# A change to a kernel

A Trainium2 kernel in raw Bass. Each change is traced through the code before it is run; then its result is given, and at the end why.

## The inputs

From the reference program:

~~~python
kernel_name = 'mk_adj_preln_d1_adj_r2_6f37b6'
_drawn_inputs = setup_inputs
def setup_inputs(seed: int=0):
    np.random.seed(seed)
    _w = jnp.asarray
    def _rec_inputs():
        import jax
        import jax.numpy as jnp
        _gk = jax.random.key(seed)
        x = -0.0005207 + 1.001 * jax.random.normal(jax.random.fold_in(_gk, 1), (4096, 128), jnp.float32)
        _a = jax.random.bernoulli(jax.random.fold_in(_gk, 2), 0.000976562, (4096, 4096))
        _a = jnp.logical_or(_a, jnp.swapaxes(_a, -1, -2))
        _a = jnp.logical_or(_a, jnp.eye(4096, dtype=bool))
        _af = _a.astype(jnp.float32)
        _af = _af * jax.random.uniform(jax.random.fold_in(_gk, 3), (4096, 4096), jnp.float32, 0.05, 1)
        adj = _af
        return (x, adj)
    x, adj = _rec_inputs()
    def _L0_gnn_setup():
        import jax, jax.numpy as jnp
        import numpy as np
        D_IN = 128
        D_ATTN = 64
        STEPS = 2
        TOP_P = 0.9
        TAU = 1.0
        LN_EPS = 1e-05
        N_NODES = 4096
        def _top_p_attention(X, W1, W2, W3):
            q = X @ W1.T @ W2.T
            k = X @ W3.T
            logits = q @ k.T / TAU
            probs = jax.nn.softmax(logits, axis=-1)
            idx = jnp.argsort(-probs, axis=-1)
            sp = jnp.take_along_axis(probs, idx, axis=-1)
            cs = jnp.cumsum(sp, axis=-1)
            keep_sorted = cs - sp < TOP_P
            rows = jnp.arange(probs.shape[0])[:, None]
            mask = jnp.zeros(probs.shape, dtype=bool).at[rows, idx].set(keep_sorted)
            A = probs * mask
            return A / jnp.maximum(A.sum(-1, keepdims=True), 1e-12)
        key = jax.random.key(seed)
        ks = jax.random.split(key, 8)
        N, d, da, steps = (N_NODES, D_IN, D_ATTN, STEPS)
        X = jax.random.normal(ks[0], (N, d), dtype=jnp.float32)
        S = jax.random.uniform(ks[1], (N, N), dtype=jnp.float32)
        W1 = jax.random.normal(ks[2], (da, d), dtype=jnp.float32) / np.sqrt(d)
        W2 = jax.random.normal(ks[3], (da, da), dtype=jnp.float32) / np.sqrt(da)
        W3 = jax.random.normal(ks[4], (da, d), dtype=jnp.float32) / np.sqrt(d)
        U1 = jax.random.normal(ks[5], (steps, d, d), dtype=jnp.float32) / np.sqrt(d)
        U2 = jax.random.normal(ks[6], (steps, d, d), dtype=jnp.float32) / np.sqrt(d)
        ln_g = jnp.ones((d,), dtype=jnp.float32)
        ln_b = jnp.zeros((d,), dtype=jnp.float32)
        return {'X': X, 'S': S, 'W1': W1, 'W2': W2, 'W3': W3, 'U1': U1, 'U2': U2, 'ln_g': ln_g, 'ln_b': ln_b}
    _L0_gnn_all = _L0_gnn_setup()
    _L0_gnn_in = {k: v for k, v in _L0_gnn_all.items() if k in ('W1', 'W2', 'W3', 'U1', 'U2', 'ln_g', 'ln_b')}
    del _L0_gnn_all
    return {'x': x, 'adj': adj, 'L0_gnn_W1': _L0_gnn_in['W1'], 'L0_gnn_W2': _L0_gnn_in['W2'], 'L0_gnn_W3': _L0_gnn_in['W3'], 'L0_gnn_U1': _L0_gnn_in['U1'], 'L0_gnn_U2': _L0_gnn_in['U2'], 'L0_gnn_ln_g': _L0_gnn_in['ln_g'], 'L0_gnn_ln_b': _L0_gnn_in['ln_b']}
def setup_inputs(seed=0):
    import zlib
    import numpy as np
    out = dict(_drawn_inputs(seed))
    spreads = {'L0_gnn_ln_g': (1.0, 0.2), 'L0_gnn_ln_b': (0.0, 0.1)}
    factors = {}
    for name, (base, spread) in spreads.items():
        noise = np.random.default_rng([zlib.crc32(name.encode()), seed]).standard_normal(out[name].shape)
        drawn = base * np.exp(spread * noise) if base else spread * noise
        out[name] = jnp.asarray(drawn.astype(out[name].dtype))
    for name, factor in factors.items():
        out[name] = (out[name] * factor).astype(out[name].dtype)
    return out
~~~

## The kernel

This version passes the check below. Parts that the changes do not touch are left out, as marked.

~~~python
import concourse.bass as bass
from concourse import mybir
from contextlib import ExitStack
def top_p_graph_mix(nc, x, adj_t, w1_t, w2_tt, w3_tt, u_t, gain, shift, ident_d, out, xf_rows):
    f32, f16, bf16, i32 = mybir.dt.float32, mybir.dt.float16, mybir.dt.bfloat16, mybir.dt.int32
    ALU, ACT, AX = mybir.AluOpType, mybir.ActivationFunctionType, mybir.AxisListType
    P = 128
    N, D = x.shape
    T = N // P
    PAIRS = T // 2
    GROUPS = T // 4
    STEPS = 2
    DE = D + 2
    CH = 1024
    NCH = N // CH
    SJ = 4
    NSC = T // 2 // SJ
    SEG = 256
    NSEG = N // SEG
    ROUNDS = 6
    NTOP = 8 * ROUNDS
    KQ = 10.0
    SHIFT = 13.0
    QS = 256.0
    LS = 1.0 / (QS * QS)
    TAIL = 0.1
    Z10 = 1.2815516
    B10 = 1.7549833
    LN_EPS = 1e-5
    LNR = 2.0 ** -8
    EPS_COLLAPSE = 1.0 + 2.0 ** -22
    with ExitStack() as ctx:
        def sb(name, shape, dt=f32):
            return ctx.enter_context(nc.sbuf_tensor(name, shape, dt))
        def sem(name):
            return ctx.enter_context(nc.semaphore(name))
        e = [[sb(f"e{k}{v}", [P, N]) for v in range(2)] for k in range(2)]
        pm = [sb(f"pm{v}", [P, N]) for v in range(2)]
        hE = sb("hE", [P, T * DE])
        xaE = sb("xaE", [P, T * DE])
        xf = sb("xf", [P, T * D])
        q16 = sb("q16", [P, N], f16)
        k_hi = sb("k_hi", [P, N], f16)
        k_lo = sb("k_lo", [P, N], f16)
        junk = sb("junk", [P, N], bf16)
        s_ring = [sb(f"s_ring{i}", [P, SJ * 512]) for i in range(2)]
        pt = [sb(f"pt{i}", [P, 512]) for i in range(2)]
        out_t = sb("out_t", [P, 512])
        q1s = out_t[0:64, :]
        ident = sb("ident", [P, P])
        ones = sb("ones", [P, NTOP])
        w1 = sb("w1", [P, 64])
        w2 = sb("w2", [64, P])
        w3 = sb("w3", [P, P])
        zf = sb("zf", [P, 512])
        qhi = zf[:].bitcast(f16)[:, 0:512]
        rinv = sb("rinv", [P, T])
        rs = sb("rs", [P, 8])
        mu_row = sb("mu_row", [P, T])
        ks = sb("ks", [P, 1])
# ... lines 61 to 75 left out
        lg = [ctx.enter_context(nc.psum_tensor(f"lg{i}", [P, CH], f32)) for i in range(2)]
        aux = [ctx.enter_context(nc.psum_tensor(f"aux{i}", [P, 512], f32)) for i in range(2)]
        sacc = ctx.enter_context(nc.psum_tensor("sacc", [P, 512], f32))
        pv = ctx.enter_context(nc.psum_tensor("pv", [P, 512], f32))
        RS = 264
        ld_x, ld_w = sem("ld_x"), sem("ld_w")
        consts = sem("consts")
        ln_a, ln_b, ln_c, ln_d = sem("ln_centred"), sem("ln_squares"), sem("ln_var"), sem("ln_rstd")
        h_ready = sem("h_ready")
        su_xt, su_xts, su_q1, su_q1s = sem("su_xt"), sem("su_xts"), sem("su_q1"), sem("su_q1s")
        su_qk, su_split, su_ks, su_mu, su_done = (sem("su_qk"), sem("su_split"), sem("su_ks"),
                                                  sem("su_mu"), sem("su_done"))
        s_loaded = [sem(f"s_loaded{i}") for i in range(2)]
        s_used = [sem(f"s_used{i}") for i in range(2)]
        l_ready, l_evac, neg_ready = sem("l_ready"), sem("l_evac"), sem("neg_ready")
        act_step, pool_t = sem("act_step"), sem("pool_t")
        masked, aux_ready, pt_ready, pt_used = sem("masked"), sem("aux_ready"), sem("pt_ready"), sem("pt_used")
        pv_read = sem("pv_read")
        s_evac, st_ready, s_scaled = sem("s_evac"), sem("st_ready"), sem("s_scaled")
        zf_stored = sem("zf_stored")
        ld_f, fin_tr, fin_ts, fin_z, fin_h, fin_out, stored, fin_free = (sem("ld_f"), sem("fin_tr"), sem("fin_ts"),
                                                               sem("fin_z"), sem("fin_h"), sem("fin_out"), sem("stored"), sem("fin_free"))
        def row_tile(buf, t, w=D):
            return buf[:, bass.ds(t * DE, w)]
        srcE = [hE, xaE]
        src_f = [hE, xf]
        fw = [DE, D]
        fin_src = e[0][1]
        x_fin = e[0][0]
        h2 = e[1][0]
        sq = e[1][1]
        FT = [pm[0][:, 512 * a:512 * (a + 1)] for a in range(4)]
        gsb, bsb = pm[1][:, 0:D], pm[1][:, D:2 * D]
        us = [pm[1][:, D * (2 + a):D * (3 + a)] for a in range(4)]
        def by_tile(buf, n=T, w=D):
            return buf.rearrange("p (t d) -> p t d", d=w)
        block = ctx.enter_context(nc.Block())
        @block.sync
        def _(sp):
            sp.dma_start(by_tile(e[0][0][:]), x.rearrange("(t p) d -> p t d", p=P)).then_inc(ld_x, 16)
            for dst, src in ((w1, w1_t), (w2, w2_tt), (w3, w3_tt), (ident, ident_d)):
                sp.dma_start(dst[:], src).then_inc(ld_w, 16)
            for s in range(STEPS):
                def blocks(g, first=False):
                    for c in range(2 * NSC):
                        i = c % 2
                        if not (first and c < 2):
                            sp.wait_ge(s_used[i], (s * GROUPS + g) * NSC + c // 2)
                        sp.dma_start(s_ring[i][:], adj_t[bass.ds(g, 1), c].rearrange("g p n -> (g p) n")
                                     ).then_inc(s_loaded[i], 16)
                blocks(0, s == 0)
                with sp.Fori(1, GROUPS) as g:
                    blocks(g)
            sp.wait_ge(fin_h, 1)
            sp.wait_ge(zf_stored, 16 * GROUPS)
            sp.dma_start(by_tile(x_fin[:]), x.rearrange("(t p) d -> p t d", p=P)).then_inc(ld_f, 16)
            sp.dma_start(fin_src[:].rearrange("p (g n) -> p g n", n=4 * D), xf_rows.rearrange("g p n -> p g n")).then_inc(ld_f, 16)
            for a in range(4):
                sp.dma_start(us[a], u_t[a]).then_inc(ld_f, 16)
            sp.dma_start(gsb, gain).then_inc(ld_f, 16)
            sp.dma_start(bsb, shift).then_inc(ld_f, 16)
            sp.wait_ge(fin_out, 1)
            sp.dma_start(out.rearrange("(t p) d -> p t d", p=P), by_tile(h2[:])).then_inc(stored, 16)
            sp.wait_ge(stored, 16)
        @block.gpsimd
        def _(pool):
            def op(ins):
                pool.drain()
            g_ = nc.gpsimd
            tt, ts = g_.tensor_tensor, g_.tensor_scalar
            for c, val in enumerate((0.5, 2.718281828459045, -1.0, -0.5, 1.0 / N, LNR, -LNR, float(N))):
                g_.memset(cst[:, 2 * c:2 * c + 2], val)
            pool.drain()
            HALF, EULER, NEG1, NEGH, R_N, POSR, NEGR, NUM = (cst[:, 2 * c:2 * c + 2] for c in range(8))
            def rstd(n):
                pool.wait_ge(ln_c, n + 1)
                v = st32[:, 2 * T:3 * T]
                op(ts(v, v, 1.0 / D, LN_EPS, ALU.mult, ALU.add))
                tt(v, v, NEGH[:, 0:1].broadcast_to([P, T]), ALU.pow).then_inc(ln_d, 1)
            def pair(s, pr, k):
                gp = s * PAIRS + pr
                m = {n: t_[:] for n, t_ in stat[k].items()}
                z, d, t0, t1, t2, q, a, b, c = (m[n] for n in ("z", "d", "t0", "t1", "t2", "q", "a", "b", "c"))
                def clip(o, src, lo, hi):
                    for v in range(2):
                        c_ = slice(v, v + 1)
                        ts(o[:, c_], src[:, c_], lo[:, c_], hi if isinstance(hi, float) else hi[:, c_], ALU.max, ALU.min)
                    pool.drain()
                pool.wait_ge(act_step, 4 * gp + 1)
                op(tt(a, z, R_N, ALU.mult))
                op(tt(b, a, NEGR, ALU.pow))
# ... lines 167 to 184 left out
                op(tt(q, q, m["pw"], ALU.mult))
                pool.wait_ge(act_step, 4 * gp + 2)
                op(tt(b, m["g0"], NUM, ALU.add))
                op(tt(b, b, t0, ALU.mult))
# ... lines 189 to 202 left out
                def before_count(ta, tb):
                    op(tt(m["w"], ta, tb, ALU.add))
                    op(ts(m["w"], m["w"], 0.25, None, ALU.mult))
                    op(tt(b, tb, ta, ALU.subtract))
                    op(ts(m["bh"], b, 0.5, None, ALU.mult))
                    op(ts(m["kq"], q, KQ, None, ALU.mult))
                    op(tt(b, b, b, ALU.mult))
                    op(tt(c, q, q, ALU.mult))
                    op(tt(m["bb"], b, c, ALU.add))
                    op(tt(m["it"], tb, NEG1, ALU.pow))
                    op(ts(b, tb, 0.6, None, ALU.mult))
                    op(ts(c, tb, 1.6, None, ALU.mult))
# ... lines 215 to 228 left out
                before_count(t0, t1)
                pool.wait_ge(act_step, 4 * gp + 3)
                secant(t1, t2, m["l0"], m["l1"], m["g0"], m["g1"])
                ts(m["nt"], t2, -1.0, None, ALU.mult).then_inc(pool_t, 1)
                op(ts(q, q, KQ, None, ALU.mult))
                before_count(t1, t2)
                pool.wait_ge(act_step, 4 * gp + 4)
                secant(t2, t0, m["l1"], m["l0"], m["g1"], m["g2"])
                op(ts(a, q, SHIFT, None, ALU.mult))
                op(tt(a, a, t0, ALU.add))
                op(ts(b, m["g2"], 40.0 - N, 2.0, ALU.is_le, ALU.mult))
                ts(q, q, KQ, None, ALU.mult)
                for v in range(2):
                    last = ts(m["hi"][:, v:v + 1], a[:, v:v + 1], b[:, v:v + 1], None, ALU.max)
                last.then_inc(pool_t, 1)
            rstd(0)
            for s in range(STEPS):
                def group(g):
                    for u in range(2):
                        pair(s, 2 * g + u, u)
                def store(g):
                    pool.wait_ge(s_scaled, GROUPS + g + 1)
                    pool.dma_start(xf_rows[bass.ds(g, 1)].rearrange("g p n -> (g p) n"), zf[:]).then_inc(zf_stored, 16)
                if s == 0:
                    with pool.Fori(0, GROUPS) as g:
                        group(g)
                else:
                    group(0)
                    with pool.Fori(1, GROUPS) as g:
                        pair(s, 2 * g, 0)
                        store(g - 1)
                        pair(s, 2 * g + 1, 1)
                    store(GROUPS - 1)
            rstd(1)
            rstd(2)
        @block.scalar
        def _(act):
            a_ = nc.scalar.activation
            def squares(n, dst, src):
                act.wait_ge(ln_a, n + 1)
                a_(dst, src, ACT.Square).then_inc(ln_b, 1)
            def setup(s):
                for c in range(N // 512):
                    i = 8 * s + c
                    act.wait_ge(su_xt, i + 1)
                    if c >= 2:
                        act.wait_ge(su_qk, i - 1)
                    a_(pt[c % 2][:], aux[c % 2][:], ACT.Copy).then_inc(su_xts, 1)
                    act.wait_ge(su_q1, i + 1)
                    a_(q1s, sacc[0:64, :], ACT.Copy).then_inc(su_q1s, 1)
            def propagated(s, g):
                act.wait_ge(s_used[1], (s * GROUPS + g + 1) * NSC)
                a_(out_t[:], sacc[:], ACT.Copy).then_inc(s_evac, 1)
            def exp(s, pr, k, v):
                gp = s * PAIRS + pr
                m = stat[k]
                if v == 0:
                    act.wait_ge(neg_ready, gp + 1)
                last = a_(e[k][v][:], e[k][v][:], ACT.Exp, bias=m["negm"][:, v:v + 1], scale=LS,
                          accum_out=m["z"][:, v:v + 1])
                if v == 1:
                    last.then_inc(act_step, 1)
            def probe(s, pr, k, n, name, v, first=False, last=False):
                act.drain()
                if first:
                    act.wait_ge(pool_t, 4 * (s * PAIRS + pr) + n + 1)
                m = stat[k]
                i = a_(junk[:], e[k][v][:], ACT.Relu if name == "f" else ACT.Sign,
                       bias=m["nt"][:, v:v + 1], accum_out=m[name][:, v:v + 1])
                if last:
                    i.then_inc(act_step, 1)
            def transposed(s, pr, lo, hi):
                gp = s * PAIRS + pr
                for i in range(lo, hi):
                    idx = 16 * gp + i
                    act.wait_ge(aux_ready, idx + 1)
                    if s > 0 or i >= 2 or not isinstance(pr, int) or pr > 0:
                        act.wait_ge(pt_used, idx - 1)
                    a_(pt[i % 2][:], aux[i % 2][:], ACT.Copy).then_inc(pt_ready, 1)
            EARLY = 4
            def phase(s, p, k, before, after, group_end=None):
                exp(s, p, k, 0)
                if before:
                    transposed(s, p - 2, EARLY, EARLY + 3)
                exp(s, p, k, 1)
                if before:
                    transposed(s, p - 2, EARLY + 3, 16)
                probe(s, p, k, 0, "f", 0, first=True)
                probe(s, p, k, 0, "f", 1)
                probe(s, p, k, 0, "g0", 0)
                probe(s, p, k, 0, "g0", 1, last=True)
                probe(s, p, k, 1, "g1", 0, first=True)
                probe(s, p, k, 1, "g1", 1, last=True)
                if group_end is not None:
                    propagated(s, group_end)
                probe(s, p, k, 2, "g2", 0, first=True)
                if after:
                    transposed(s, p - 1, 0, EARLY // 2)
                probe(s, p, k, 2, "g2", 1, last=True)
                if after:
                    transposed(s, p - 1, EARLY // 2, EARLY)
            squares(0, pm[0][:], e[0][0][:])
            for s in range(STEPS):
                setup(s)
                phase(s, 0, 0, False, False)
                phase(s, 1, 1, False, True)
                with act.Fori(1, GROUPS) as g:
                    phase(s, 2 * g, 0, True, True, group_end=g - 1)
                    phase(s, 2 * g + 1, 1, True, True)
                transposed(s, PAIRS - 2, EARLY, 16)
                propagated(s, GROUPS - 1)
                transposed(s, PAIRS - 1, 0, 16)
            squares(1, sq[:], h2[:])
            for g in range(GROUPS):
                for a in range(4):
                    i = 4 * g + a
                    act.wait_ge(fin_tr, i + 1)
                    if g > 0 and a == 0:
                        act.wait_ge(fin_z, g)
                    a_(FT[a], aux[a % 2][:], ACT.Copy).then_inc(fin_ts, 1)
            squares(2, sq[:], h2[:])
        @block.vector
        def _(dve):
            v_ = nc.vector
            B = "p t d -> p t d"
            def op(ins):
                dve.drain()
            def ln_centre(n, buf, w_out=None):
                b3 = by_tile(buf)
                mean = st32[:, 0:T]
                op(v_.tensor_reduce(mean, b3, AX.X, ALU.add))
                op(v_.tensor_scalar(mean, mean, 1.0 / D, None, ALU.mult))
                v_.tensor_tensor(b3, b3, mean.unsqueeze(2).broadcast_to([P, T, D]), ALU.subtract).then_inc(ln_a, 1)
            def ln_var(n, sqb):
                dve.wait_ge(ln_b, n + 1)
                v_.tensor_reduce(st32[:, 2 * T:3 * T], by_tile(sqb), AX.X, ALU.add).then_inc(ln_c, 1)
                dve.wait_ge(ln_d, n + 1)
            rstd_b = st32[:, 2 * T:3 * T].unsqueeze(2).broadcast_to([P, T, D])
            def relu_rows(dst3, src):
                v_.scalar_tensor_tensor(dst3, by_tile(src), 0.0, rstd_b, ALU.max, ALU.mult).then_inc(h_ready, 1)
            def split(s):
                for c in range(N // 512):
# ... lines 371 to 378 left out
                    v_.scalar_tensor_tensor(k_lo[:, cols], kp, QS, k_hi[:, cols], ALU.mult, ALU.subtract
                                            ).then_inc(su_split, 1)
                    dve.drain()
                op(v_.tensor_reduce(ks[:], k_hi[:], AX.X, ALU.add))
                v_.tensor_scalar(ks16[:], ks[:], 1.0 / N, None, ALU.mult).then_inc(su_ks, 1)
                dve.wait_ge(su_mu, s + 1)
                v_.tensor_scalar(mu_row[:], sacc[:, 0:T], LS, None, ALU.mult).then_inc(su_done, 1)
                dve.drain()
            def evacuate(s, pr, k):
                gp = s * PAIRS + pr
                for v in range(2):
                    for c in range(NCH):
                        i = v * NCH + c
                        dve.wait_ge(l_ready, 2 * NCH * gp + i + 1)
                        v_.tensor_scalar(e[k][v][:, CH * c:CH * (c + 1)], lg[i % 2][:], 1.0, None, ALU.mult, ALU.max,
                                         accum_out=mx[:, i:i + 1]).then_inc(l_evac, 1)
# ... lines 395 to 397 left out
                op(v_.tensor_scalar(m["negm"][:], sm[:, 60:62], -LS, None, ALU.mult))
                v_.tensor_tensor(m["mu"][:], mu_row[:, bass.ds(2 * pr, 2)], m["negm"][:], ALU.add).then_inc(neg_ready, 1)
                dve.drain()
            LH, V8, TC, OK, DONE, TS, LOB, HIB, HI, A1, A2, A3, PAR = (sm[:, 2 * i:2 * i + 2] for i in range(13))
            def window_masks(k):
                for v in range(2):
                    v_.scalar_tensor_tensor(pm[v][:], e[k][v][:], HI[:, v:v + 1], e[k][v][:], ALU.is_lt, ALU.mult,
                                            accum_out=LH[:, v:v + 1])
                dve.drain()
# ... lines 407 to 435 left out
            def open_rows(reg):
                op(v_.tensor_tensor(A2, DONE[:, 0:1].broadcast_to([P, 2]), DONE, ALU.mult))
                op(v_.tensor_scalar(flag[:, 0:1], A2[:, 1:2], 0.5, None, ALU.is_lt))
                op(v_.transpose(flag_t[:], flag[:]))
                op(v_.tensor_reduce(flag_t[:, 0:1], flag_t[:, 0:32], AX.X, ALU.max))
                for q in range(1, 4):
                    v_.tensor_copy(flag_t[0:1, q:q + 1], flag_t[32 * q:32 * q + 1, 0:1])
                dve.drain()
                op(v_.tensor_reduce(flag_i[0:1, 0:1], flag_t[0:1, 0:4], AX.X, ALU.max))
                dve.load(reg, flag_i[0:1, 0:1])
            def retry(k, reg):
# ... lines 447 to 454 left out
                op(v_.tensor_tensor(LOB, LOB, A1, ALU.max))
                op(v_.reciprocal(A1, HI))
                op(v_.tensor_tensor(A2, d, LH, ALU.subtract))
                op(v_.tensor_tensor(A1, A1, A2, ALU.mult))
# ... lines 459 to 481 left out
            def settle():
                op(v_.tensor_scalar(A1, DONE, -1.0, 1.0, ALU.mult, ALU.add))
                op(v_.tensor_tensor(A1, A1, OK, ALU.mult))
                op(v_.tensor_tensor(A2, A1, TC, ALU.mult))
                op(v_.tensor_tensor(TS, TS, A2, ALU.add))
                op(v_.tensor_tensor(DONE, DONE, A1, ALU.add))
            def attended(s, pr, u):
                gp = s * PAIRS + pr
                dve.wait_ge(pt_used, 16 * gp + 16)
                dst = xaE if s == 0 else hE
                for v in range(2):
                    v_.reciprocal(sm[:, 40 + v:41 + v], pv[:, DE * v + D:DE * v + D + 1])
                if s == 0:
                    if u == 0:
                        v_.tensor_scalar(rs[:, 0:4], pv[:, RS:RS + 4], 1.0, None, ALU.add)
                    else:
                        v_.tensor_tensor(rs[:, 4:8], rs[:, 0:4], pv[:, RS:RS + 4], ALU.add)
                dve.drain()
                if s == 0 and u == 1:
                    v_.reciprocal(rinv[:, bass.ds((pr - 1) * 2, 4)], rs[:, 4:8])
                for v in range(2):
                    last = v_.tensor_scalar(row_tile(dst, 2 * pr + v), pv[:, DE * v:DE * v + D], sm[:, 40 + v:41 + v],
                                            None, ALU.mult)
                last.then_inc(pv_read, 1)
                dve.drain()
            def scaled(s, g):
                dve.wait_ge(st_ready, s * GROUPS + g + 1)
                w = fw[s]
                prev = src_f[s][:, bass.ds(g * (4 * w), 4 * w)].rearrange("p (t d) -> p t d", d=w)[:, :, 0:D]
                if s == 1:
                    if not isinstance(g, int) or g > 0:
                        dve.wait_ge(zf_stored, 16 * g)
                dst = xf[:, bass.ds(g * (4 * D), 4 * D)] if s == 0 else zf[:]
                z3 = by_tile(sacc[:], 4)
                t3 = by_tile(zf[:], 4)
                op(v_.tensor_tensor(t3, z3, prev, ALU.add))
                v_.tensor_tensor(by_tile(dst, 4), t3, rinv[:, bass.ds(g * 4, 4)].unsqueeze(2).broadcast_to([P, 4, D]),
                                 ALU.mult).then_inc(s_scaled, 1)
                dve.drain()
            def finish(s, pr, k, reg, between):
                gp = s * PAIRS + pr
                m = stat[k]
                dve.wait_ge(pool_t, 4 * gp + 4)
                v_.tensor_copy(HI, m["hi"][:])
                v_.memset(DONE, 0.0)
# ... lines 527 to 529 left out
                v_.memset(HIB, 2.5)
                dve.drain()
                if s > 0 or not isinstance(pr, int) or pr > 0:
                    dve.wait_ge(aux_ready, 16 * gp)
                window_masks(k)
                between()
                window_search(k)
                settle()
                open_rows(reg)
                with dve.While(lambda: dve.snap(reg) > 0):
                    retry(k, reg)
                for v in range(2):
                    v_.scalar_tensor_tensor(pm[v][:], e[k][v][:], TS[:, v:v + 1], e[k][v][:], ALU.is_ge, ALU.mult
                                            ).then_inc(masked, 1)
                dve.drain()
            reg = dve.alloc_register("open_rows")
            v_.memset(flag[:], 0.0)
            v_.memset(ones[:], 1.0)
            for buf in (hE, xaE):
                last = v_.memset(by_tile(buf[:], T, DE)[:, :, D:DE], 1.0)
            last.then_inc(consts, 1)
            dve.wait_ge(ld_x, 16)
            ln_centre(0, e[0][0][:])
            ln_var(0, pm[0][:])
            relu_rows(by_tile(hE[:], T, DE)[:, :, 0:D], e[0][0][:])
            dve.drain()
            for s in range(STEPS):
                split(s)
                evacuate(s, 0, 0)
                evacuate(s, 1, 1)
                def group(g, first=False, last=False):
                    for u in range(2):
                        pr = 2 * g + u
                        def between():
                            if not (first and u == 0):
                                attended(s, pr - 1, 1 - u)
                            if u == 0 and not first:
                                scaled(s, g - 1)
                        finish(s, pr, u, reg, between)
                        if not last:
                            evacuate(s, pr + 2, u)
# ... lines 571 to 581 left out
            dve.wait_ge(ln_b, 2)
            v_.tensor_reduce(st32[:, 2 * T:3 * T], by_tile(sq[:]), AX.X, ALU.add).then_inc(ln_c, 1)
            dve.wait_ge(ln_d, 2)
            op(v_.scalar_tensor_tensor(by_tile(h2[:]), by_tile(h2[:]), 0.0, rstd_b, ALU.max, ALU.mult))
# ... lines 586 to 591 left out
            dve.wait_ge(ln_b, 3)
            v_.tensor_reduce(st32[:, 2 * T:3 * T], by_tile(sq[:]), AX.X, ALU.add).then_inc(ln_c, 1)
            dve.wait_ge(ln_d, 3)
            op(v_.tensor_tensor(by_tile(h2[:]), by_tile(h2[:]), rstd_b, ALU.mult))
# ... lines 596 to 599 left out
        def _(pe):
            mm, tr = nc.tensor.matmul, nc.tensor.transpose
            def setup(s):
                if s == 0:
                    pe.wait_ge(ld_w, 64)
                    pe.wait_ge(consts, 1)
                    pe.wait_ge(h_ready, 1)
                else:
                    pe.wait_ge(pv_read, PAIRS)
                    pe.wait_ge(s_scaled, GROUPS)
                for c in range(N // 512):
                    i = 8 * s + c
                    if c >= 2:
                        pe.wait_ge(su_xts, i - 1)
                    for m in range(4):
                        last = tr(aux[c % 2][:, P * m:P * (m + 1)], row_tile(srcE[s], 4 * c + m), ident[:])
                    last.then_inc(su_xt, 1)
                    pe.wait_ge(su_xts, i + 1)
                    if i > 0:
                        pe.wait_ge(su_q1s, i)
                    mm(sacc[0:64, :], w1[:], pt[c % 2][:], start=True, stop=True).then_inc(su_q1, 1)
                    pe.wait_ge(su_q1s, i + 1)
                    if c >= 2:
                        pe.wait_ge(su_split, i - 1)
                    mm(lg[c % 2][:, 0:512], w2[:], q1s, start=True, stop=True)
                    mm(lg[c % 2][:, 512:1024], w3[:], pt[c % 2][:], start=True, stop=True).then_inc(su_qk, 1)
                pe.wait_ge(su_ks, s + 1)
                for t in range(T):
                    last = mm(sacc[:, t:t + 1], q16[:, P * t:P * (t + 1)], ks16[:], start=True, stop=True)
                last.then_inc(su_mu, 1)
                pe.wait_ge(su_done, s + 1)
            def logits(s, pr, i):
                v, c = divmod(i, NCH)
                idx = 2 * NCH * (s * PAIRS + pr) + i
                if s > 0 or i >= 2 or not isinstance(pr, int) or pr > 0:
                    pe.wait_ge(l_evac, idx - 1)
                q = q16[:, bass.ds((2 * pr + v) * P, P)]
                for h in range(2):
                    o = lg[i % 2][:, 512 * h:512 * (h + 1)]
                    cols = slice(CH * c + 512 * h, CH * c + 512 * (h + 1))
                    mm(o, q, k_hi[:, cols], start=True, stop=False)
                    last = mm(o, q, k_lo[:, cols], start=False, stop=True)
                last.then_inc(l_ready, 1)
            def propagate(s, g, u):
                if u == 0 and (not isinstance(g, int) or g > 0):
                    pe.wait_ge(s_scaled, s * GROUPS + g)
                for c in range(NSC):
                    cc = NSC * u + c
                    i = cc % 2
                    pe.wait_ge(s_loaded[i], 16 * ((s * GROUPS + g) * NSC + cc // 2 + 1))
                    for j in range(SJ):
                        n = cc * SJ + j
                        last = mm(sacc[:], src_f[s][:, n * fw[s]:n * fw[s] + D], s_ring[i][:, 512 * j:512 * (j + 1)],
                                  start=n == 0, stop=n == T - 1)
                        if s == 0:
                            for m in range(4):
                                last = mm(pv[:, RS + m:RS + m + 1], s_ring[i][:, 512 * j + P * m:512 * j + P * (m + 1)],
                                          ones[:, 0:1], start=c == 0 and j == 0 and m == 0,
                                          stop=c == NSC - 1 and j == SJ - 1, skip_group_check=True)
                    last.then_inc(s_used[i], 1)
            def attend(s, pr, v, q):
                idx = 16 * (s * PAIRS + pr) + 8 * v + q
                pe.wait_ge(pt_ready, idx + 1)
                for j in range(4):
                    t = 4 * q + j
                    last = mm(pv[:, DE * v:DE * v + D + 1], pt[q % 2][:, P * j:P * (j + 1)],
                              row_tile(srcE[s], t, D + 1), start=t == 0, stop=t == T - 1)
                last.then_inc(pt_used, 1)
            def iteration(s, g, u, last_group=False):
                pr = 2 * g + u
                gp = s * PAIRS + pr
                started = s > 0 or u > 0 or not isinstance(g, int) or g > 0
                if not last_group:
                    logits(s, pr + 2, 0)
                    logits(s, pr + 2, 1)
                if s == 0 and started:
                    pe.wait_ge(pv_read, gp)
                propagate(s, g, u)
                if s > 0:
                    pe.wait_ge(pv_read, gp)
                for n in range(16):
                    v, q = divmod(n, 8)
                    if q == 0:
                        pe.wait_ge(masked, 2 * gp + v + 1)
                    if started or n >= 2:
                        pe.wait_ge(pt_ready, 16 * gp + n - 1)
                    for m in range(4):
                        t = 4 * q + m
                        last = tr(aux[q % 2][:, P * m:P * (m + 1)], pm[v][:, P * t:P * (t + 1)], ident[:])
                    last.then_inc(aux_ready, 1)
                    if n in (3, 4, 5) and not last_group:
                        logits(s, pr + 2, 2 * n - 4)
                        logits(s, pr + 2, 2 * n - 3)
                    if n > 0:
                        attend(s, pr, *divmod(n - 1, 8))
                attend(s, pr, 1, 7)
                if u == 1:
                    pe.wait_ge(s_evac, s * GROUPS + g + 1)
                    for m in range(4):
                        last = tr(sacc[:, P * m:P * (m + 1)], out_t[:, P * m:P * (m + 1)], ident[:])
                    last.then_inc(st_ready, 1)
            for s in range(STEPS):
                setup(s)
                for pr in range(2):
                    for i in range(2 * NCH):
                        logits(s, pr, i)
                for u in range(2):
                    iteration(s, 0, u)
                with pe.Fori(1, GROUPS - 1) as g:
                    for u in range(2):
                        iteration(s, g, u)
                for u in range(2):
                    iteration(s, GROUPS - 1, u, last_group=True)
            pe.wait_ge(ld_f, 16 * 8)
            rows = ((xf, D), (xaE, DE), (fin_src, D), (hE, DE))
            for g in range(GROUPS):
                for a, (src, w) in enumerate(rows):
                    i = 4 * g + a
                    if i >= 2:
                        pe.wait_ge(fin_ts, i - 1)
                    for m in range(4):
                        t = 4 * g + m
                        last = tr(aux[a % 2][:, P * m:P * (m + 1)], src[:, w * t:w * t + D], ident[:])
                    last.then_inc(fin_tr, 1)
                pe.wait_ge(fin_ts, 4 * g + 4)
                if g >= 2:
                    pe.wait_ge(fin_free, g - 1)
                for m in range(4):
                    for a in range(4):
                        last = mm(lg[g % 2][:, P * m:P * (m + 1)], FT[a][:, P * m:P * (m + 1)], us[a],
                                  start=a == 0, stop=a == 3)
                last.then_inc(fin_z, 1)
    return nc
_IN = ["x", "adj_t", "w1_t", "w2_tt", "w3_tt", "u_t", "gain", "shift", "ident"]
def kernel(x, adj, L0_gnn_W1, L0_gnn_W2, L0_gnn_W3, L0_gnn_U1, L0_gnn_U2, L0_gnn_ln_g, L0_gnn_ln_b):
    import numpy as np
    import concourse.bacc as bacc
    from concourse import mybir
    from concourse.bass_utils import run_bass_kernel_spmd
# ... lines 739 to 751 left out
    args = [nc.dram_tensor(f"in_{k}", arrays[k].shape, mybir.dt.from_np(arrays[k].dtype), kind="ExternalInput").ap()
            for k in _IN]
    out = nc.dram_tensor("out_0", x.shape, mybir.dt.float32, kind="ExternalOutput").ap()
    rows = nc.dram_tensor("xf_rows", (n // 512, 128, 512), mybir.dt.float32, kind="Internal").ap()
# ... lines 756 to 759 left out
~~~

## The check

Each version is built for the chip and then run in the instruction-level simulator with its race detector on. The run must end, and the outputs must be finite and agree with the reference within bounds. A version can fail by a data race, a semaphore race, a deadlock, NaN or inf, wrong values, a read of memory that it has not written, or a refusal by the build. The simulator fills memory that was never written with NaN and refuses most reads of bytes that still belong to an earlier tile. The race detector takes semaphore waits and drains, with what follows from them, as order. Queue order serves between TensorE's matmuls and transposes, except in the row-tile case below; on another engine it does not order a compute instruction's write after an earlier compute instruction's read, whatever the distance. It also counts as data races, when nothing orders them, two engines on one PSUM bank and 32-partition quadrant, reads included; two matmuls from different row tiles of one tiling mode into one bank and quadrant; and two Pool instructions in which different Q7 cores both read or both write the same 16 partitions, the cores being counted from each operand's start partition. A wait on an engine's compute instruction covers its earlier compute instructions. Most reads of SBUF or PSUM bytes last written under another tensor's name are refused, padding included.

## Change 1, to the kernel above

~~~diff
--- before.py
+++ after.py
@@ -91,7 +91,7 @@
         act_step, pool_t = sem("act_step"), sem("pool_t")
         masked, aux_ready, pt_ready, pt_used = sem("masked"), sem("aux_ready"), sem("pt_ready"), sem("pt_used")
         pv_read = sem("pv_read")
-        s_evac, st_ready, s_scaled = sem("s_evac"), sem("st_ready"), sem("s_scaled")
+        s_scaled = sem("s_scaled")
         zf_stored = sem("zf_stored")
         ld_f, fin_tr, fin_ts, fin_z, fin_h, fin_out, stored, fin_free = (sem("ld_f"), sem("fin_tr"), sem("fin_ts"),
                                                                sem("fin_z"), sem("fin_h"), sem("fin_out"), sem("stored"), sem("fin_free"))
@@ -107,6 +107,8 @@
         FT = [pm[0][:, 512 * a:512 * (a + 1)] for a in range(4)]
         gsb, bsb = pm[1][:, 0:D], pm[1][:, D:2 * D]
         us = [pm[1][:, D * (2 + a):D * (3 + a)] for a in range(4)]
+        def prop(m, w=D):
+            return sacc[:, DE * m:DE * m + w] if m < 3 else pv[:, RS:RS + w]
         def by_tile(buf, n=T, w=D):
             return buf.rearrange("p (t d) -> p t d", d=w)
         block = ctx.enter_context(nc.Block())
@@ -116,9 +118,14 @@
             for dst, src in ((w1, w1_t), (w2, w2_tt), (w3, w3_tt), (ident, ident_d)):
                 sp.dma_start(dst[:], src).then_inc(ld_w, 16)
             for s in range(STEPS):
+                def store(g):
+                    sp.wait_ge(s_scaled, GROUPS + g + 1)
+                    sp.dma_start(xf_rows[bass.ds(g, 1)].rearrange("g p n -> (g p) n"), zf[:]).then_inc(zf_stored, 16)
                 def blocks(g, first=False):
                     for c in range(2 * NSC):
                         i = c % 2
+                        if c == 2 and s == 1 and not (isinstance(g, int) and g == 0):
+                            store(g - 1)
                         if not (first and c < 2):
                             sp.wait_ge(s_used[i], (s * GROUPS + g) * NSC + c // 2)
                         sp.dma_start(s_ring[i][:], adj_t[bass.ds(g, 1), c].rearrange("g p n -> (g p) n")
@@ -126,6 +133,8 @@
                 blocks(0, s == 0)
                 with sp.Fori(1, GROUPS) as g:
                     blocks(g)
+                if s == 1:
+                    store(GROUPS - 1)
             sp.wait_ge(fin_h, 1)
             sp.wait_ge(zf_stored, 16 * GROUPS)
             sp.dma_start(by_tile(x_fin[:]), x.rearrange("(t p) d -> p t d", p=P)).then_inc(ld_f, 16)
@@ -246,19 +255,8 @@
                 def group(g):
                     for u in range(2):
                         pair(s, 2 * g + u, u)
-                def store(g):
-                    pool.wait_ge(s_scaled, GROUPS + g + 1)
-                    pool.dma_start(xf_rows[bass.ds(g, 1)].rearrange("g p n -> (g p) n"), zf[:]).then_inc(zf_stored, 16)
-                if s == 0:
-                    with pool.Fori(0, GROUPS) as g:
-                        group(g)
-                else:
-                    group(0)
-                    with pool.Fori(1, GROUPS) as g:
-                        pair(s, 2 * g, 0)
-                        store(g - 1)
-                        pair(s, 2 * g + 1, 1)
-                    store(GROUPS - 1)
+                with pool.Fori(0, GROUPS) as g:
+                    group(g)
             rstd(1)
             rstd(2)
         @block.scalar
@@ -276,9 +274,6 @@
                     a_(pt[c % 2][:], aux[c % 2][:], ACT.Copy).then_inc(su_xts, 1)
                     act.wait_ge(su_q1, i + 1)
                     a_(q1s, sacc[0:64, :], ACT.Copy).then_inc(su_q1s, 1)
-            def propagated(s, g):
-                act.wait_ge(s_used[1], (s * GROUPS + g + 1) * NSC)
-                a_(out_t[:], sacc[:], ACT.Copy).then_inc(s_evac, 1)
             def exp(s, pr, k, v):
                 gp = s * PAIRS + pr
                 m = stat[k]
@@ -306,7 +301,7 @@
                         act.wait_ge(pt_used, idx - 1)
                     a_(pt[i % 2][:], aux[i % 2][:], ACT.Copy).then_inc(pt_ready, 1)
             EARLY = 4
-            def phase(s, p, k, before, after, group_end=None):
+            def phase(s, p, k, before, after):
                 exp(s, p, k, 0)
                 if before:
                     transposed(s, p - 2, EARLY, EARLY + 3)
@@ -319,8 +314,6 @@
                 probe(s, p, k, 0, "g0", 1, last=True)
                 probe(s, p, k, 1, "g1", 0, first=True)
                 probe(s, p, k, 1, "g1", 1, last=True)
-                if group_end is not None:
-                    propagated(s, group_end)
                 probe(s, p, k, 2, "g2", 0, first=True)
                 if after:
                     transposed(s, p - 1, 0, EARLY // 2)
@@ -333,10 +326,9 @@
                 phase(s, 0, 0, False, False)
                 phase(s, 1, 1, False, True)
                 with act.Fori(1, GROUPS) as g:
-                    phase(s, 2 * g, 0, True, True, group_end=g - 1)
+                    phase(s, 2 * g, 0, True, True)
                     phase(s, 2 * g + 1, 1, True, True)
                 transposed(s, PAIRS - 2, EARLY, 16)
-                propagated(s, GROUPS - 1)
                 transposed(s, PAIRS - 1, 0, 16)
             squares(1, sq[:], h2[:])
             for g in range(GROUPS):
@@ -491,30 +483,30 @@
                 dst = xaE if s == 0 else hE
                 for v in range(2):
                     v_.reciprocal(sm[:, 40 + v:41 + v], pv[:, DE * v + D:DE * v + D + 1])
-                if s == 0:
-                    if u == 0:
-                        v_.tensor_scalar(rs[:, 0:4], pv[:, RS:RS + 4], 1.0, None, ALU.add)
-                    else:
-                        v_.tensor_tensor(rs[:, 4:8], rs[:, 0:4], pv[:, RS:RS + 4], ALU.add)
-                dve.drain()
-                if s == 0 and u == 1:
-                    v_.reciprocal(rinv[:, bass.ds((pr - 1) * 2, 4)], rs[:, 4:8])
+                dve.drain()
                 for v in range(2):
                     last = v_.tensor_scalar(row_tile(dst, 2 * pr + v), pv[:, DE * v:DE * v + D], sm[:, 40 + v:41 + v],
                                             None, ALU.mult)
                 last.then_inc(pv_read, 1)
                 dve.drain()
             def scaled(s, g):
-                dve.wait_ge(st_ready, s * GROUPS + g + 1)
+                dve.wait_ge(s_used[1], (s * GROUPS + g + 1) * NSC)
                 w = fw[s]
                 prev = src_f[s][:, bass.ds(g * (4 * w), 4 * w)].rearrange("p (t d) -> p t d", d=w)[:, :, 0:D]
-                if s == 1:
+                dst = xf[:, bass.ds(g * (4 * D), 4 * D)] if s == 0 else zf[:]
+                z3 = sacc[:, 0:3 * DE].rearrange("p (t d) -> p t d", d=DE)
+                t3 = by_tile(zf[:], 4)
+                if s == 0:
+                    v_.tensor_scalar(rs[:, 0:3], z3[:, :, D], 1.0, None, ALU.add)
+                    v_.tensor_scalar(rs[:, 3:4], pv[:, RS + D:RS + D + 1], 1.0, None, ALU.add)
+                else:
                     if not isinstance(g, int) or g > 0:
                         dve.wait_ge(zf_stored, 16 * g)
-                dst = xf[:, bass.ds(g * (4 * D), 4 * D)] if s == 0 else zf[:]
-                z3 = by_tile(sacc[:], 4)
-                t3 = by_tile(zf[:], 4)
-                op(v_.tensor_tensor(t3, z3, prev, ALU.add))
+                v_.tensor_tensor(t3[:, 0:3, :], z3[:, :, 0:D], prev[:, 0:3, :], ALU.add)
+                v_.tensor_tensor(t3[:, 3, :], prop(3), prev[:, 3, :], ALU.add)
+                dve.drain()
+                if s == 0:
+                    op(v_.reciprocal(rinv[:, bass.ds(g * 4, 4)], rs[:, 0:4]))
                 v_.tensor_tensor(by_tile(dst, 4), t3, rinv[:, bass.ds(g * 4, 4)].unsqueeze(2).broadcast_to([P, 4, D]),
                                  ALU.mult).then_inc(s_scaled, 1)
                 dve.drain()
@@ -643,19 +635,17 @@
             def propagate(s, g, u):
                 if u == 0 and (not isinstance(g, int) or g > 0):
                     pe.wait_ge(s_scaled, s * GROUPS + g)
+                w = D + 1 if s == 0 else D
                 for c in range(NSC):
                     cc = NSC * u + c
                     i = cc % 2
                     pe.wait_ge(s_loaded[i], 16 * ((s * GROUPS + g) * NSC + cc // 2 + 1))
                     for j in range(SJ):
                         n = cc * SJ + j
-                        last = mm(sacc[:], src_f[s][:, n * fw[s]:n * fw[s] + D], s_ring[i][:, 512 * j:512 * (j + 1)],
-                                  start=n == 0, stop=n == T - 1)
-                        if s == 0:
-                            for m in range(4):
-                                last = mm(pv[:, RS + m:RS + m + 1], s_ring[i][:, 512 * j + P * m:512 * j + P * (m + 1)],
-                                          ones[:, 0:1], start=c == 0 and j == 0 and m == 0,
-                                          stop=c == NSC - 1 and j == SJ - 1, skip_group_check=True)
+                        for m in range(4):
+                            last = mm(prop(m, w), s_ring[i][:, 512 * j + P * m:512 * j + P * (m + 1)],
+                                      src_f[s][:, n * fw[s]:n * fw[s] + w],
+                                      start=n == 0, stop=n == T - 1, skip_group_check=True)
                     last.then_inc(s_used[i], 1)
             def attend(s, pr, v, q):
                 idx = 16 * (s * PAIRS + pr) + 8 * v + q
@@ -687,17 +677,12 @@
                         t = 4 * q + m
                         last = tr(aux[q % 2][:, P * m:P * (m + 1)], pm[v][:, P * t:P * (t + 1)], ident[:])
                     last.then_inc(aux_ready, 1)
-                    if n in (3, 4, 5) and not last_group:
-                        logits(s, pr + 2, 2 * n - 4)
-                        logits(s, pr + 2, 2 * n - 3)
+                    if n in (1, 2, 3) and not last_group:
+                        logits(s, pr + 2, 2 * n)
+                        logits(s, pr + 2, 2 * n + 1)
                     if n > 0:
                         attend(s, pr, *divmod(n - 1, 8))
                 attend(s, pr, 1, 7)
-                if u == 1:
-                    pe.wait_ge(s_evac, s * GROUPS + g + 1)
-                    for m in range(4):
-                        last = tr(sacc[:, P * m:P * (m + 1)], out_t[:, P * m:P * (m + 1)], ident[:])
-                    last.then_inc(st_ready, 1)
             for s in range(STEPS):
                 setup(s)
                 for pr in range(2):
~~~

### Trace

1. Hunks in order.
- Semaphores `s_evac` and `st_ready` go; `s_scaled` stays.
- New `prop(m, w)`: m = 0..2 gives `sacc` columns 130m..130m+w, m = 3 gives `pv` columns 264..264+w.
- SP gains `store(g)`: waits `s_scaled`, stores `zf`, increments `zf_stored`. It is called at c == 2 of each later step-1 group and after the loop.
- Pool loses `store`; all its groups run in one loop.
- ACT loses `propagated`, the copy of `sacc` to `out_t`.
- `attended` loses the row-sum work. `scaled` now waits on `s_used[1]`, reads `sacc` and `pv` directly, and forms `rs` and `rinv`.
- `propagate` swaps operands: adjacency is stationary, features are moving, four outputs per n, w = 129 in step 0 and 128 in step 1.
- `iteration` moves the logits from n = 3, 4, 5 to n = 1, 2, 3 and drops the transposes back into `sacc`.

2. Removed waits. The printed users of `s_evac` were PE's wait and ACT's increment; those of `st_ready` were PE's increment and DVE's wait. All four are gone. `out_t` remains as `q1s`. No printed orphan is left.

3. Operands. T = 32, GROUPS = 8, PAIRS = 16, NSC = 4, DE = 130. The stationary slice is [128,128], the moving slice [128,129] or [128,128]. `prop(2,129)` ends at column 389 and `prop(3,129)` at 393, both within 512. In step 0, column D of each `hE` tile is 1.0 from the memset loop whose last memset increments `consts`, so column 128 of each output is a row sum. `z3` spans 0:390, but only columns 0:D and D are read, which step 0 writes. DVE's adds take one PSUM input and one SBUF input, which is legal.

4. SP store: can it hang? For g = 1 in step 1, blocks c = 0 and 1 wait for `s_used` of the previous group, then `store(0)` waits `s_scaled` >= 9. `scaled(1,0)` waits `s_used[1]` >= (8+1)*4 = 36, which PE's group 0 reaches, and for g = 0 its `zf_stored` wait is for 0, met at once. `scaled(1,1)` needs `zf_stored` >= 16, which `store(0)` supplies. The last store needs 16, reached by group 7's scaling, whose call is in lines left out. No cycle shows in the printed lines.

5. Logits at n = 1..3: i = 2..7. At i = 2 the wait is `l_evac` >= 8(gp+2)+1, one chunk of pair pr+2. DVE evacuates that after `finish(pr)`, which has already given the two `masked` increments PE needs; `evacuate` shows no wait on later transposes. At n = 3 the preceding attends have needed pt copies 0 and 1 only, and ACT issues copies 0..3 early, in phase pr+1. All of pair pr+2's logits therefore precede the copies ACT makes during phase pr+2. No deadlock.

6. DVE reads of `sacc` and `pv` in `scaled`. `s_used[1]` >= (s*8+g+1)*4 is the increment of cc = 7 of the group, the last matmul over n = 28..31 and all m. TensorE completes in order, so the earlier ones are covered. The next writer of `sacc` is `propagate` with u = 0, which waits `s_scaled` >= s*8+g for the group before. This part is ordered.

7. Question: do the four accumulations keep their bits? At n = 0 the code issues m = 0, 1, 2 into `sacc`, each with `start=n == 0` true. The Trainium skill's PSUM page states that a first matmul clears the written bits of the whole 2 KiB bank on the quadrants it writes, leaving data alone. M = 128 covers all quadrants.
- m = 0 sets columns 0..128.
- m = 1 clears those and sets 130..258.
- m = 2 clears both and sets 260..388.
At n = 1, m = 0 and m = 1 have `start` false on clear bits, so they overwrite. The n = 0 term is lost for two of every four row tiles. `skip_group_check=True` does not change the flags.

8. The m = 3 output sits in `pv` beside the attention sums. For u = 0, n = 0..15 accumulate; then `attend` issues matmuls with `start=t == 0` at v = 0 and v = 1 into the same bank, clearing the bits of 264..392. At u = 1, n = 16 has `start` false and overwrites, so the first half of the sum is lost. The old code restarted its row sums per u and added the halves in `rs`; that addition is removed. Values are finite but wrong.

9. Question: is PE's new write to `pv` in step 1 ordered after DVE's reads in `attended`? The unchanged lines are `if s == 0 and started: pe.wait_ge(pv_read, gp)` before `propagate`, and `if s > 0: pe.wait_ge(pv_read, gp)` after it. Formerly step-1 `propagate` wrote only `sacc`, so the late wait sufficed. Now `prop(3)` writes `pv` in step 1 too.

10. Trip s = 1, g = 0, u = 0: setup waits `pv_read` >= 16, so all step-0 reads are done. For g > 0, u = 0 the wait is `s_scaled` >= 8+g. In `between`, `attended(s, 2g-1, ..)` precedes `scaled(s, g-1)` on DVE, so that wait covers the reads. Those trips close.

11. Trip s = 1, g = 0, u = 1, gp = 17. PE has finished `attend` of pair 16, giving `pt_used` = 16*16+16 = 272. DVE's `attended(1, 0, ..)` waits for 272, then reads `pv` columns 128 and 258 by `reciprocal`, then 0..127 and 130..257 by `tensor_scalar`, then increments `pv_read` to 17. PE goes on to these waits:
- `logits(1, 2, 0)` and `(1, 2, 1)` wait `l_evac` up to 8*18 = 144, the evacuations of pair 17. DVE performs those before `finish` of pair 16, hence before this `attended`.
- `propagate(1, 0, 1)` skips `s_scaled` since u = 1, and waits only `s_loaded`. SP's loads there wait on `s_used`, and no store precedes them in group 0.
- `pv_read` >= 17 and `masked` come after `propagate`.
So nothing orders the `prop(3)` writes after the DVE reads.

12. Middle trip g = 4, u = 1: SP's store(3) waits `s_scaled` >= 12, from `scaled(1,3)`, which DVE runs before `attended` of pair 8 of the step. It gives no order either. The same holds at g = 7. The columns differ, but the bank and quadrants are shared; the Trainium skill's PSUM page says collisions go by bank and quadrant, so disjoint columns do not help.

13. Weighing. The lost accumulations in steps 7 and 8 are certain, yet they show only when the final output is compared. The unordered PE write against DVE read on `pv` exists on every u = 1 trip of step 1, and the detector would meet it during the run, before any comparison. Step 0 is guarded by the early `pv_read` wait. Left-out lines of `finish` and `window_search` sit on the DVE side and cannot add a wait to PE's printed path before `propagate`. The forecast is a data race on the `pv` bank, with wrong values standing behind it.

Verdict before the run: it fails with a data race (chance of passing: 2 in 100).

### Result

The version failed with a data race.

~~~text
PsumBankConflict: PSUM bank conflict (core 0): DVE READ(pv) and the earlier PE WRITE(pv) both use PSUM bank 7, partitions 0-31, and nothing orders them: the earlier instruction is PE instruction #4088 and engine DVE is only synchronized with PE instructions through #4048.
Prior Instruction I-8887 :  PE Matmult out=[dt.float32@pv_set+264:[[512, 128], [1, 128]]] in=[dt.float32@xf_set+2944:[[4096, 128], [1, 128]], dt.float32@s_ring1_set+1920:[[2048, 128], [1, 128]]] start_tensor_calc=False stop_tensor_calc=False tile_size=(128, 128) tile_position=(0, 0)  update:S[s_used1]++1
Current Instruction I-4657 : DVE Reciprocal wait:S[pt_used]>=272 out=[dt.float32@sm_set+40:[[64, 128], [1, 1]]] in=[dt.float32@pv_set+128:[[512, 128], [1, 1]]] 
~~~

## Trying a fix

Step 11 found this: the `PE Matmult` at `pv_set+264` precedes DVE's `Reciprocal` with `pt_used` 272, unordered on bank 7. Steps 7 and 8 hold the bit losses. The repair keeps step 1 in `sacc`, starts each bank once and saves step 0's fourth half sum.

~~~diff
--- before.py
+++ after.py
@@ -108,5 +108,7 @@
         gsb, bsb = pm[1][:, 0:D], pm[1][:, D:2 * D]
         us = [pm[1][:, D * (2 + a):D * (3 + a)] for a in range(4)]
-        def prop(m, w=D):
+        def prop(m, w):
+            if w == D:
+                return sacc[:, D * m:D * (m + 1)]
             return sacc[:, DE * m:DE * m + w] if m < 3 else pv[:, RS:RS + w]
         def by_tile(buf, n=T, w=D):
@@ -484,4 +486,7 @@
                 for v in range(2):
                     v_.reciprocal(sm[:, 40 + v:41 + v], pv[:, DE * v + D:DE * v + D + 1])
+                if s == 0 and u == 0:
+                    v_.tensor_tensor(zf[:, 3 * D:4 * D], pv[:, RS:RS + D], row_tile(hE, 2 * pr + 3), ALU.add)
+                    v_.tensor_scalar(rs[:, 4:5], pv[:, RS + D:RS + D + 1], 1.0, None, ALU.add)
                 dve.drain()
                 for v in range(2):
@@ -495,14 +500,15 @@
                 prev = src_f[s][:, bass.ds(g * (4 * w), 4 * w)].rearrange("p (t d) -> p t d", d=w)[:, :, 0:D]
                 dst = xf[:, bass.ds(g * (4 * D), 4 * D)] if s == 0 else zf[:]
-                z3 = sacc[:, 0:3 * DE].rearrange("p (t d) -> p t d", d=DE)
+                z3 = sacc[:, 0:3 * DE].rearrange("p (t d) -> p t d", d=DE) if s == 0 else by_tile(sacc[:], 4)
                 t3 = by_tile(zf[:], 4)
                 if s == 0:
                     v_.tensor_scalar(rs[:, 0:3], z3[:, :, D], 1.0, None, ALU.add)
-                    v_.tensor_scalar(rs[:, 3:4], pv[:, RS + D:RS + D + 1], 1.0, None, ALU.add)
+                    v_.tensor_tensor(rs[:, 3:4], rs[:, 4:5], pv[:, RS + D:RS + D + 1], ALU.add)
+                    v_.tensor_tensor(t3[:, 0:3, :], z3[:, :, 0:D], prev[:, 0:3, :], ALU.add)
+                    v_.tensor_tensor(zf[:, 3 * D:4 * D], zf[:, 3 * D:4 * D], pv[:, RS:RS + D], ALU.add)
                 else:
                     if not isinstance(g, int) or g > 0:
                         dve.wait_ge(zf_stored, 16 * g)
-                v_.tensor_tensor(t3[:, 0:3, :], z3[:, :, 0:D], prev[:, 0:3, :], ALU.add)
-                v_.tensor_tensor(t3[:, 3, :], prop(3), prev[:, 3, :], ALU.add)
+                    v_.tensor_tensor(t3, z3, prev, ALU.add)
                 dve.drain()
                 if s == 0:
@@ -644,7 +650,10 @@
                         n = cc * SJ + j
                         for m in range(4):
+                            half = s == 0 and m == 3
                             last = mm(prop(m, w), s_ring[i][:, 512 * j + P * m:512 * j + P * (m + 1)],
                                       src_f[s][:, n * fw[s]:n * fw[s] + w],
-                                      start=n == 0, stop=n == T - 1, skip_group_check=True)
+                                      start=(c == 0 and j == 0) if half else (n == 0 and m == 0),
+                                      stop=(c == NSC - 1 and j == SJ - 1) if half else n == T - 1,
+                                      skip_group_check=True)
                     last.then_inc(s_used[i], 1)
             def attend(s, pr, v, q):
~~~

Step 1 no longer writes `pv` in `propagate`, so its late `pv_read` wait suffices. One `start` on `sacc` leaves the other outputs clear to be overwritten. In step 0 DVE saves the `pv` half before `pv_read`, and `s_scaled` covers the second. The new risk is the use of `zf` and `rs` between `attended` and `scaled`, if a left-out line writes them. The drains and the printed call order make that unlikely. Chance of passing: 86 in 100.

The patched version passed the check.

The run confirms that the race is gone and the outputs agree; the patched version was not run on a chip. The patch cures both faults and keeps step 1's late `pv_read` wait, though neither hunk group ran alone. It takes back two small parts of the change: step 1's fourth output goes to `sacc` instead of `pv`, and step 0's `attended` again saves a half sum for `scaled` to add. "starts each bank once" is false of `pv`: in step 0 each half starts it, and so does each `attend` output. The forecast's trust in left-out lines about `zf` and `rs` held in this run.

## Why change 1 failed

The deciding rule is the check's: two engines on one bank and quadrant need an order even where the columns differ. Before the change, step 1's `propagate` wrote only `sacc`, and step 0, which wrote `pv`, waited first. The Trainium skill's PSUM page says that such a collision gives status 1004 and mostly wrong read data, so a chip would be harmed whenever the accesses overlap.

The trace in hindsight. The forecast was right, and step 11 decided it.

Step 11 has a false check: "`logits(1, 2, 0)` and `(1, 2, 1)` wait `l_evac` up to 8*18 = 144". With u = 1, `pr + 2` is 3, so the waits are 151 and 152 = 8*19. They concern pair 18, which DVE evacuates after `finish` of pair 16, yet still before the `attended` inside `finish` of pair 17, so the conclusion holds.

Step 6's "The next writer of `sacc` is `propagate`" fails at the step boundary: `setup(1)` writes it, behind `pe.wait_ge(s_scaled, GROUPS)`.

Step 4 left one call to unprinted lines. The lost sums of steps 7 and 8 were never compared in the failing version, since its run stopped at the race. The patched version changes the `start` flags, keeps step 0's first half in `zf` and `rs`, and puts all four outputs of step 1 in `sacc`.

To carry over. When a change sends a matmul output into a PSUM bank and quadrant that another engine still reads, check that some wait which covers those reads stands before the new write on every trip, even if the columns are disjoint.
